# A change to a kernel

A Trainium2 kernel in raw Bass. Each change is traced through the code before it is run; then its result is given, and at the end why.

## The inputs

From the reference program:

~~~python
kernel_name = 'mk_perceiver_d1_seqx_r8_d3f6a2'
~~~

The reference program's inputs, by name, type and shape:

~~~text
x: float32 [1, 128, 512]
ctx_4096: float32 [1, 2048, 512]
mask_BxSxS2_ff0: float32 [1, 128, 2048]
L0_xattn_wq: float32 [512, 4096]
L0_xattn_wk: float32 [512, 1024]
L0_xattn_wv: float32 [512, 1024]
L0_xattn_wo: float32 [4096, 512]
L0_attn_in_proj_w: float32 [18560, 512]
L0_attn_conv_w: float32 [10240, 1, 4]
L0_attn_conv_b: float32 [10240]
L0_attn_dt_bias: float32 [128]
L0_attn_A_log: float32 [128]
L0_attn_D: float32 [128]
L0_attn_norm_weight: float32 [8192]
L0_attn_out_proj_w: float32 [512, 8192]
L0_ffn_weight_quantized: int32 [131072]
L0_ffn_weight_scales: float32 [512, 32]
L0_ffn_weight_zero_points: int32 [512, 32]
L0_ffn_bias: float32 [512]
~~~

## The kernel

This version passes the check below. Parts that the changes do not touch are left out, as marked.

~~~python
from contextlib import ExitStack
import numpy as np
import concourse.bass as bass
from concourse import mybir
F32 = mybir.dt.float32
F32R = mybir.dt.float32r
F16 = mybir.dt.float16
I32 = mybir.dt.int32
ALU = mybir.AluOpType
ACT = mybir.ActivationFunctionType
X_AXIS = mybir.AxisListType.X
P = 128
DM = 512
KC = DM // P
SK = 2048
KB = SK // 512
KT = SK // P
G = 8
HG = 4
# ... lines 20 to 31 left out
PAIRS = (slice(0, KC // 2), slice(KC // 2, KC))
HALF_STEPS = KT // 2
# ... lines 34 to 37 left out
SUM_STEPS = (1, 3)
LAST_SPREAD = 12
VALUE_TURN = 9
def at_least(eng, sem, count):
    if not isinstance(count, int) or count > 0:
        eng.wait_ge(sem, count)
def keep_wait_apart(eng):
    eng.nop(nofuse=True)
def build(nc, x, mask, ctx_t, rope_k_cos, rope_k_sin, rope_q_cos, rope_q_sin, wk, wv, wq, wo, w_dt, w_bc,
          w_hs, w_gate, w_out, conv_w, conv_b, dt_bias, a_log, d_skip, norm_w, q_packed, q_scale, q_zero,
          q_bias, out):
    with ExitStack() as whole:
        def sb(name, shape, dt=F32, scope=whole):
            return scope.enter_context(nc.sbuf_tensor(name, shape, dt))
        xres = sb("xres", [P, DM])
        for_q = ExitStack()
        qx_lo = sb("qx_lo", [P, KC, P], F32R, for_q)
        qx_hi = sb("qx_hi", [P, KC, P], F32R, for_q)
        for_q.close()
        xn = sb("xn", [P, DM])
        bias_bc = sb("bias_bc", [P, DM])
        xnT = sb("xnT", [P, KC, P])
        ident = sb("ident", [P, P])
        ones = sb("ones", [P, P])
        ones_r = sb("ones_r", [P, P], F32R)
        ident_r = sb("ident_r", [P, P], F32R)
        stats = sb("stats", [P, 2, 6])
        mean_var = sb("mean_var", [P, 2])
        var_eps = sb("var_eps", [P, 1])
        rstd = sb("rstd", [P, 1])
        half_neg = sb("half_neg", [P, 1])
# ... lines 69 to 74 stand in the diff
        v_lo = sb("v_lo", [P, KT, DH], F32R, attn)
        cos_k = sb("cos_k", [P, SK], F32, attn)
        sin_k = sb("sin_k", [P, SK], F32, attn)
        under_mask = ExitStack()
        high_23 = sb("high_23", [P, 2, SK], F16, under_mask)
        under_mask.close()
        mask_sb = sb("mask_sb", [P, SK], F32, attn)
        under_parts = ExitStack()
        high_01 = sb("high_01", [P, 2, SK], F16, under_parts)
        under_parts.close()
        pt_hi_01 = sb("pt_hi_01", [P, 2, 512], F32R, attn)
        pt_lo_01 = sb("pt_lo_01", [P, 2, 512], F32R, attn)
        third = ExitStack()
        sb("rope_a_first", [P, 512], F32, third)
# ... lines 89 to 91 left out
        third.close()
        to_turn = ExitStack()
        rope_a_r = sb("rope_a_r", [P, 2, 512], F32R, to_turn)
        rope_b_r = sb("rope_b_r", [P, 2, 512], F32R, to_turn)
        to_turn.close()
# ... lines 97 to 100 left out
        wqo_hi = sb("wqo_hi", [P, KC, 512], F32R, attn)
        under_weights = ExitStack()
        pt_hi_third = sb("pt_hi_third", [P, 512], F32R, under_weights)
        under_weights.close()
        wk_hi = sb("wk_hi", [P, KC, DH], F32R, attn)
        wv_hi = sb("wv_hi", [P, KC, DH], F32R, attn)
        arriving = ExitStack()
        wk_raw = sb("wk_raw", [P, KC, DH], F32, arriving)
        wv_raw = sb("wv_raw", [P, KC, DH], F32, arriving)
        wqo_raw = sb("wqo_raw", [P, KC, 512], F32, arriving)
        arriving.close()
        under_weights = ExitStack()
        pt_lo_third = sb("pt_lo_third", [P, 512], F32R, under_weights)
        under_weights.close()
        wk_lo = sb("wk_lo", [P, KC, DH], F32R, attn)
        wv_lo = sb("wv_lo", [P, KC, DH], F32R, attn)
        wqo_lo = sb("wqo_lo", [P, KC, 512], F32R, attn)
        pt_hi = [pt_hi_01[:, 0, :], pt_hi_01[:, 1, :], pt_hi_third[:, :]]
        pt_lo = [pt_lo_01[:, 0, :], pt_lo_01[:, 1, :], pt_lo_third[:, :]]
# ... lines 120 to 128 left out
        stage = ExitStack()
        ctx_raw = sb("ctx_raw", [P, KB, KC, 512], F32, stage)
        stage.close()
        output = ExitStack()
        attn_hi = sb("attn_hi", [P, HG, P], F32R, output)
        attn_lo = sb("attn_lo", [P, HG, P], F32R, output)
        output.close()
        turned = ExitStack()
        probs_r = sb("probs_r", [P, HG, SK], F32R, turned)
        turned.close()
        in_halves = ExitStack()
        halves = sb("halves", [P, HG, 2, SK], F16, in_halves)
        in_halves.close()
        probs = sb("probs", [P, HG, SK], F32, attn)
        attn.close()
        mam = ExitStack()
        arriving = ExitStack()
        w_gate_sb = sb("w_gate_sb", [P, 2, KC, 512], F32, arriving)
        arriving.close()
# ... lines 148 to 160 left out
        early = ExitStack()
        digits = sb("digits", [P, KC, DM // 2, 2], I32, early)
        early.close()
        early = ExitStack()
        levels = sb("levels", [P, KC, DM], F32, early)
        early.close()
        wT = sb("wT", [P, KC, DM], F32, mam)
        second_bc = ExitStack()
        w_bc_sb = sb("w_bc_sb", [P, 2, KC, 512], F32, second_bc)
        second_bc.close()
        w_out_lo = sb("w_out_lo", [P, 2, KC, 512], F32R, mam)
        weights = sb("weights", [P, KC, DM], F32, mam)
        last_y = ExitStack()
        y_last_hi = sb("y_last_hi", [P, 4, P], F32R, last_y)
        y_last_lo = sb("y_last_lo", [P, 4, P], F32R, last_y)
        last_y.close()
# ... lines 177 to 180 left out
        pre = ExitStack()
        bc_acc = sb("bc_acc", [P, 4 * BCC, P], F32, pre)
        bc_act = sb("bc_act", [P, 4 * BCC, P], F32, pre)
        pre.close()
# ... lines 185 to 194 left out
        to_turn = ExitStack()
        y_r = sb("y_r", [P, 2, 512], F32R, to_turn)
        to_turn.close()
        y = sb("y", [P, 2, 512], F32, mam)
        conv = sb("conv", [P, 2, 4, P], F32, mam)
        to_turn = ExitStack()
        hsT_r = sb("hsT_r", [P, 2, 4, P], F32R, to_turn)
        to_turn.close()
# ... lines 203 to 209 left out
        mam.close()
# ... lines 211 to 237 left out
        names = """consts_ready rounded_ready mask_in bias_in wk_in wv_in
            wq_in wo_in out_stored xres_half_added norm_stats norm_agg norm_eps norm_rstd xn_ready xnT_mm xnT_ready
            qx_hi_ready qx_lo_ready first_wq_hi first_wq_lo wq_hi_ready wq_lo_ready wo_hi_ready wo_lo_ready
            attn_hi_ready attn_lo_ready ctx_hi_ready ctx_lo_ready wk_hi_ready wk_lo_ready wv_hi_ready wv_lo_ready
            kproj_ready krope_mul krope_add k_hi_ready k_lo_ready qproj_ready qrope_mul qrope_add qT_mm qT_hi_ready
            qT_lo_ready vproj_ready v_copied vT_mm v_hi_ready v_lo_ready scores_ready scores_masked neg_max_ready
            probs_ready high_half_ready low_half_ready pv_step pT_mm pt_hi_ready pt_lo_ready pv_ready inv_sum_ready inv_hi_ready inv_lo_ready diag_ready
# ... lines 245 to 255 left out
        turned_high = [whole.enter_context(nc.semaphore(f"turned_high{i}")) for i in range(2)]
        turned_low = [whole.enter_context(nc.semaphore(f"turned_low{i}")) for i in range(2)]
# ... lines 258 to 262 left out
        def _(sp):
# ... lines 264 to 271 left out
            for i, two in enumerate(PAIRS):
                sp.dma_start(ctx_raw[:, 0, two, :], ctx_t[:, two, 0:512]).then_inc(first_ctx_in[i], 16)
            sp.dma_start(wqo_raw[:, :, :], wq[0]).then_inc(s["wq_in"], 16)
# ... lines 275 to 285 left out
            sp.wait_ge(s["qproj_ready"], 1)
            sp.dma_start(wqo_raw[:, :, :], wq[1]).then_inc(s["wq_in"], 16)
            sp.wait_ge(s["kproj_ready"], KB)
            sp.dma_start(wk_raw[:, :, :], wk[1]).then_inc(s["wk_in"], 16)
            sp.wait_ge(s["vproj_ready"], KB)
            sp.dma_start(wv_raw[:, :, :], wv[1]).then_inc(s["wv_in"], 16)
            def turn_low(g, h):
                sp.wait_ge(s["low_half_ready"], HG * g + h + 1)
                keep_wait_apart(sp)
                sp.dma_start_transpose(halves[:, h, 1, :].rearrange("p (t q) -> p t q", q=P), halves[:, h, 0, :])\
                    .then_inc(turned_low[h % 2], 16)
            def turn_high(g, h):
                sp.wait_ge(turned_low[h % 2], 32 * g + 16 * (h // 2 + 1))
                keep_wait_apart(sp)
                sp.dma_start_transpose(halves[:, h, 0, :].rearrange("p (t q) -> p t q", q=P), high_half[h])\
                    .then_inc(turned_high[h // 2], 16)
            def reload_mask(g):
# ... lines 303 to 310 stand in the diff
                turn_high(g, 1)
            def turn_last_heads(g):
                turn_low(g, 2)
                turn_low(g, 3)
                turn_high(g, 2)
                turn_high(g, 3)
            with sp.Fori(2, G) as g:
                turn_first_heads(g - 2)
                turn_last_heads(g - 2)
                reload_mask(g - 2)
                sp.wait_ge(s["pv_step"], KT * (g - 1) - 1)
                sp.dma_start(wk_raw[:, :, :], wk[g]).then_inc(s["wk_in"], 16)
                sp.wait_ge(s["vproj_ready"], KB * g)
                sp.dma_start(wv_raw[:, :, :], wv[g]).then_inc(s["wv_in"], 16)
                sp.wait_ge(s["oproj_ready"], HG * (g - 1))
                sp.dma_start(wqo_raw[:, :, :], wq[g]).then_inc(s["wq_in"], 16)
            turn_first_heads(G - 2)
            turn_last_heads(G - 2)
            reload_mask(G - 2)
            sp.wait_ge(s["oproj_ready"], HG * (G - 1))
            sp.dma_start(wqo_raw[:, :, :], wo[G - 1]).then_inc(s["wo_in"], 16)
# ... lines 332 to 334 left out
            sp.wait_ge(s["vproj_ready"], KB * G)
# ... lines 336 to 351 left out
            sp.wait_ge(s["scores_ready"], HG * KB * G)
# ... lines 353 to 390 left out
            for i, cols in enumerate(HALVES):
# ... lines 392 to 395 left out
        def _(pe):
# ... lines 397 to 400 left out
            def turn_identity(count, spare):
                for _ in range(count):
# ... lines 403 to 414 left out
            def project_k_block(g, b):
# ... lines 416 to 425 left out
                last.then_inc(s["kproj_ready"], 1)
            def project_q(g):
                if first_head(g):
                    pe.wait_ge(s["qx_lo_ready"], 1)
                for c in range(KC):
# ... lines 431 to 436 left out
                    last = pairs(oq_bank[:, :], qx_hi[:, c, :], qx_lo[:, c, :], wqo_hi[:, c, :], wqo_lo[:, c, :],
                                 c == 0, c == KC - 1)
                last.then_inc(s["qproj_ready"], 1)
# ... lines 440 to 486 left out
            def scores(g):
                pe.wait_ge(s["qT_lo_ready"], g + 1)
                for h in range(HG):
                    for b in range(KB):
                        j = KB * h + b
                        if h == 0:
                            if b in (0, KB - 1):
                                pe.wait_ge(s["xres_ready"], HG * g + 16 - HG + b // 3 + 1)
                            pe.wait_ge(s["k_lo_ready"], KB * g + b + 1)
# ... lines 496 to 498 left out
                        pairs(ring_a[b][:, :], qT_hi[:, h, :], qT_lo[:, h, :], k_hi[:, b * 512:(b + 1) * 512],
                              k_lo[:, b * 512:(b + 1) * 512], True, True).then_inc(s["scores_ready"], 1)
                    if h == 0:
                        transpose_v_block(g, KB - 1)
            def spread_inverse_sums(hi, lo):
                pe.matmul(oq_bank[:, :].rearrange("p (h t) -> p h t", h=HG), ones_r[:, :], hi, start=True, stop=False)
                pe.matmul(oq_bank[:, :].rearrange("p (h t) -> p h t", h=HG), ones_r[:, :], lo, start=False, stop=True)\
                    .then_inc(s["bcast_mm"], 1)
            def values(g, u):
                pair, step = u // HALF_STEPS, u % HALF_STEPS
                pe.wait_ge(s["pt_hi_ready"], KT * g + u + 1)
                pe.wait_ge(s["pt_lo_ready"], KT * g + u + 1)
                for j in range(2):
                    tile, cols = 2 * step + j, HALVES[j]
                    last = pairs(out_pair_bank[pair][:, 0:DM // 2], v_hi[:, tile, :], v_lo[:, tile, :],
                                 pt_hi[u % 3][:, cols], pt_lo[u % 3][:, cols], tile == 0, tile == KT - 1)
                last.then_inc(s["pv_step"], 1)
            def attend(g):
                project_v_block(g + 1, 1)
                project_v_block(g + 1, 2)
                for u in range(KT):
                    if u == HALF_STEPS:
                        pe.wait_ge(s["inverse_ready"], g + 1)
                    values(g, u)
                    if u == VALUE_TURN:
                        transpose_v_block(g + 1, 0)
                    if u == VALUE_TURN + 3:
                        transpose_v_block(g + 1, 1)
                project_v_block(g + 1, 3)
            def last_transpose(u):
                pair, tile = u // HALF_STEPS, 2 * (u % HALF_STEPS)
                if u == 0:
                    pe.wait_ge(s["probs_ready"], HG * (G - 1) + 2)
                    pe.wait_ge(s["v_lo_ready"], KB * G)
                elif u == HALF_STEPS:
                    pe.wait_ge(s["probs_ready"], HG * G - 1)
                    pe.wait_ge(s["last_exp"], KB)
                if u >= 2:
                    pe.wait_ge(s["pt_lo_ready"], KT * (G - 1) + u - 1)
                for j in range(4):
                    last = pe.transpose(ring_b[(u + 1) % 2][:, j * P:(j + 1) * P].bitcast(F32R),
                                        probs_r[:, 2 * pair + j % 2, (tile + j // 2) * P:(tile + j // 2 + 1) * P],
                                        ident_r[:, :])
                last.then_inc(s["pT_mm"], 1)
            def last_values(u):
                pair, step = u // HALF_STEPS, u % HALF_STEPS
                pe.wait_ge(s["pt_lo_ready"], KT * (G - 1) + u + 1)
                for j in range(2):
                    tile, cols = 2 * step + j, HALVES[j]
                    last = pairs(last_pv_bank[pair][:, 0:DM // 2], v_hi[:, tile, :], v_lo[:, tile, :],
                                 last_pt_hi[u % 3][:, cols], last_pt_lo[u % 3][:, cols], tile == 0,
                                 tile == KT - 1)
                if step == HALF_STEPS - 1:
                    last.then_inc(s["pv_ready"], 1)
            def last_project_out(pair, half):
                dst, cols = (oq_bank, bank[0])[half], HALVES[half]
                pe.wait_ge(s["attn_lo_ready"], 2 * (G - 1) + pair + 1)
                for h in (2 * pair, 2 * pair + 1):
                    last = pairs(dst[:, 0:DM // 2], attn_hi[:, h, :], attn_lo[:, h, :], wqo_hi[:, h, cols],
                                 wqo_lo[:, h, cols], h == 0, h == HG - 1)
                if pair == 1:
                    last.then_inc(s["half_mm"], 1)
            def attend_last():
                for u in range(KT):
                    if u == 2:
                        pe.wait_ge(s["scores_masked"], HG * KB * G - KB + 1)
# ... lines 565 to 572 left out
                last_values(KT - 2)
                pe.wait_ge(s["wo_lo_ready"], G)
                last_project_out(0, 0)
                last_values(KT - 1)
# ... lines 577 to 580 left out
            def project_out(g):
                pe.wait_ge(s["wo_lo_ready"], g + 1)
                pe.wait_ge(s["inverse_ready"], g + 1)
                for h in range(HG):
                    pe.wait_ge(s["attn_lo_ready"], 2 * g + h // 2 + 1)
                    pairs(head_out_bank[h][:, :], attn_hi[:, h, :], attn_lo[:, h, :], wqo_hi[:, h, :],
                          wqo_lo[:, h, :], True, True).then_inc(s["oproj_ready"], 1)
# ... lines 588 to 604 left out
            with pe.Fori(0, G - 1) as g:
# ... lines 606 to 610 left out
            scores(G - 1)
# ... lines 612 to 648 left out
            def last_out(i, half):
                n = CH // 2 - 1
                hi, lo = ((y_gT_hi, y_gT_lo), (y_last_hi, y_last_lo))[i]
# ... lines 652 to 655 left out
                for t in range(4):
                    pe.wait_ge(s["ygT_lo_ready"], 4 * (2 * n + i) + t + 1)
                    last = pairs(dst[:, 0:DM // 2], hi[:, t, :], lo[:, t, :], w_out_hi[:, i, t, cols],
# ... lines 659 to 739 left out
            for g in range(G):
# ... lines 741 to 756 left out
                                        ident[:, :])
                last.then_inc(s["wT_mm"], 1)
            pe.wait_ge(s["weights_ready"], 2)
            for c in range(KC):
                transpose_weights(c)
            transpose_norm(3)
            for dst, cols in zip((bank[5], bank[0]), HALVES):
                for c in range(KC):
                    pe.wait_ge(s["xnT_ready"], 2 + c // 2)
                    pe.wait_ge(s["wT_ready"], c + 1)
                    last = pe.matmul(dst[:, 0:DM // 2], xnT[:, c, :], wT[:, c, cols], start=c == 0, stop=c == KC - 1)
                last.then_inc(s["ffn_mm"], 1)
        @block.scalar
        def _(act):
# ... lines 771 to 779 stand in the diff
                               out_pair_bank[pair][:, 0:DM // 2], ACT.Copy).then_inc(s["attn_hi_ready"], 1)
            def q_high(g):
                act.wait_ge(s["qT_mm"], g + 1)
                act.activation(qT_hi[:, :, :].rearrange("p h t -> p (h t)"), ring_b[0][:, :], ACT.Copy)\
                    .then_inc(s["qT_hi_ready"], 1)
            def k_high(g, b):
                act.wait_ge(s["krope_add"], KB * g + b + 1)
                act.activation(k_hi[:, b * 512:(b + 1) * 512], rope_a[:, (b + 1) % 2, :], ACT.Copy)\
# ... lines 788 to 794 stand in the diff
                for h in range(HG):
                    act.wait_ge(s["neg_max_ready"], HG * g + h + 1)
                    act.activation(probs[:, h, :], probs[:, h, :], ACT.Exp, bias=neg_max[:, h:h + 1],
                                   accum_out=row_sum[:, h:h + 1]).then_inc(s["probs_ready"], 1)
                    act.wait_ge(s["probs_ready"], HG * g + h + 1)
                    if h == 2:
                        act.wait_ge(s["scores_masked"], HG * KB * (g + 1))
                    act.activation(high_half[h], probs[:, h, :], ACT.Copy, scale=HALF_SCALE)\
                        .then_inc(s["high_half_ready"], 1)
            def turned_high_parts(g):
                for u in range(KT):
                    pair, step = u // HALF_STEPS, u % HALF_STEPS
                    if step == 0:
                        act.wait_ge(turned_high[pair], 32 * (g + 1))
                    if u == 2:
                        act.wait_ge(s["kproj_ready"], KB * (g + 2))
                    if u >= 3:
                        act.wait_ge(s["pv_step"], KT * g + u - 2)
                    act.activation(pt_hi[u % 3].rearrange("p (t h q) -> p t h q", t=2, h=2),
                                   halves[:, 2 * pair:2 * pair + 2, 0, 2 * step * P:2 * (step + 1) * P]
                                   .rearrange("p h (t q) -> p t h q", t=2), ACT.Copy).then_inc(s["pt_hi_ready"], 1)
                    if u == SUM_STEPS[1]:
                        act.wait_ge(s["inv_sum_ready"], g + 1)
# ... lines 818 to 823 stand in the diff
                    if u == 7:
                        k_high(g + 1, 3)
                    if u == HALF_STEPS:
                        v_copy(g + 1, 1)
                    if u == HALF_STEPS + 2:
                        attn_high(g, 0)
                    if u == VALUE_TURN + 3:
                        v_high(g + 1, 0)
            def v_copy(g, b):
                act.wait_ge(s["vproj_ready"], KB * g + b + 1)
                act.wait_ge(s["krope_add"], KB * g + (KB - 1 if b == 0 else KB))
                if b >= 2:
                    act.wait_ge(s["vT_mm"], KB * g + b - 1)
                act.activation(rope_b[:, (b + 1) % 2, :], v_bank[b][:, :], ACT.Copy).then_inc(s["v_copied"], 1)
            def v_high(g, b):
                act.wait_ge(s["vT_mm"], KB * g + b + 1)
                act.activation(v_hi[:, 4 * b:4 * b + 4, :].rearrange("p t d -> p (t d)"), ring_b[b % 2][:, :],
                               ACT.Copy).then_inc(s["v_hi_ready"], 1)
# ... lines 842 to 853 left out
            def last_exps():
                for h in range(HG - 1):
                    act.wait_ge(s["neg_max_ready"], HG * (G - 1) + h + 1)
                    act.activation(probs[:, h, :], probs[:, h, :], ACT.Exp, bias=neg_max[:, h:h + 1],
                                   accum_out=row_sum[:, h:h + 1]).then_inc(s["probs_ready"], 1)
            def last_attn_high(pair):
                act.wait_ge(s["attn_out_ready"], pair + 1)
                act.activation(attn_hi[:, 2 * pair:2 * pair + 2, :].rearrange("p h t -> p (h t)"),
                               probs[:, 1, 256 * pair:256 * (pair + 1)], ACT.Copy).then_inc(s["attn_hi_ready"], 1)
            def last_pt_high():
                for u in range(KT):
                    if u == 2:
                        act.wait_ge(s["k_lo_ready"], KB * G)
                    if u % 2 == 1 and u // 2 < KB:
                        if u == 1:
                            act.wait_ge(s["neg_max_ready"], HG * G)
                        last_exp_block(u // 2)
                    act.wait_ge(s["pT_mm"], u + 1)
                    act.activation(last_pt_hi[u % 3], ring_b[(u + 1) % 2][:, :], ACT.Copy).then_inc(s["pt_hi_ready"], 1)
                    if u == LAST_SPREAD:
                        act.wait_ge(s["bcast_mm"], 1)
                        act.activation(probs[:, 2, 0:512], oq_bank[:, :], ACT.Copy).then_inc(s["bcast_ready"], 1)
                    if u == KT - 2:
                        last_attn_high(0)
            def ctx_high(b, pieces=slice(0, KC)):
                act.activation(ctx_hi[:, pieces, b * 512:(b + 1) * 512], ctx_raw[:, b, pieces, :], ACT.Copy)\
                    .then_inc(s["ctx_hi_ready"], 1)
            act.wait_ge(first_ctx_in[0], 16)
            ctx_high(0, PAIRS[0])
            act.wait_ge(s["xnT_mm"], 1)
            act.activation(qx_hi[:, :, :].rearrange("p c t -> p (c t)"), oq_bank[:, :], ACT.Copy)\
                .then_inc(s["qx_hi_ready"], 1)
            act.wait_ge(first_ctx_in[1], 16)
            ctx_high(0, PAIRS[1])
            act.wait_ge(s["wq_in"], 16)
            for two, done in zip(PAIRS, (s["first_wq_hi"], s["wq_hi_ready"])):
                act.activation(wqo_hi[:, two, :], wqo_raw[:, two, :], ACT.Copy).then_inc(done, 1)
            act.wait_ge(ctx_in[1], 16)
            ctx_high(1, PAIRS[0])
            ctx_high(1, PAIRS[1])
            def first_v_copy(b):
                act.wait_ge(s["vproj_ready"], b + 1)
                act.wait_ge(s["ctx_lo_ready"], 2 * b + 2)
                act.activation(first_v[b], first_v_bank[b][:, :], ACT.Copy).then_inc(s["v_copied"], 1)
            act.wait_ge(ctx_in[2], 16)
            ctx_high(2, PAIRS[0])
            ctx_high(2, PAIRS[1])
# ... lines 901 to 914 left out
            act.activation(rope_b[:, 0, :], first_v_bank[KB - 1][:, :], ACT.Copy).then_inc(s["v_copied"], 1)
            v_high(0, 2)
            with act.Fori(0, G - 1) as g:
# ... lines 918 to 923 left out
            v_high(G - 1, KB - 1)
# ... lines 925 to 928 left out
            act.activation(xnT[:, :, :].rearrange("p c t -> p (c t)"), oq_bank[:, :], ACT.Copy)\
                .then_inc(s["xnT_ready"], 1)
            act.wait_ge(s["xnT_ready"], 1)
            act.activation(xnT_hi[:, :, :], xnT[:, :, :], ACT.Copy).then_inc(s["xnT_hi_ready"], 1)
            act.wait_ge(s["small_in"], 112)
            act.activation(alog_bc[:, :], alog_bc[:, :], ACT.Exp).then_inc(s["neg_a"], 1)
            act.activation(same_step_bank[:, :].rearrange("p (h l) -> p h l", h=4),
                           ident[:, :].unsqueeze(1).broadcast_to([P, 4, P]), ACT.Copy).then_inc(s["same_step_ready"], 1)
# ... lines 937 to 940 left out
            for i in range(BCC):
# ... lines 942 to 950 left out
                if i == 2:
                    act.wait_ge(gate_in[0], 32)
                    act.activation(w_gate_hi[:, :, :], w_gate_sb[:, 0, :, :], ACT.Copy)\
# ... lines 954 to 959 left out
            def gate_high(n, i):
                act.wait_ge(gate_in[i], 16 * n + 32)
                act.activation(w_gate_hi[:, :, :], w_gate_sb[:, i, :, :], ACT.Copy).then_inc(s["gate_hi_ready"], 1)
            def out_high(n, i):
# ... lines 964 to 968 left out
                act.activation(w_out_hi[:, i, :, :], w_out_sb[:, i, :, :], ACT.Copy).then_inc(s["wout_hi_ready"], 1)
# ... lines 970 to 1026 left out
            act.activation(squares[:, :], hs_bank(0, 1)[:, :], ACT.Copy).then_inc(s["second_hs_copied"], 1)
# ... lines 1028 to 1036 left out
            def wT_copy(c):
                act.wait_ge(s["wT_mm"], c + 1)
                act.activation(wT[:, c, :], bank[1 + c][:, :], ACT.Copy).then_inc(s["wT_ready"], 1)
            for c in range(KC - 1):
                wT_copy(c)
            for half, cols in enumerate(HALVES):
                act.wait_ge(s["xnT_mm"], 3 + half)
                act.activation(xnT[:, PAIRS[half], :].rearrange("p c t -> p (c t)"),
                               (oq_bank, bank[6])[half][:, cols], ACT.Copy).then_inc(s["xnT_ready"], 1)
            wT_copy(KC - 1)
        @block.vector
        def _(dve):
# ... lines 1049 to 1052 left out
            def layer_norm(n, meanwhile=None):
# ... lines 1054 to 1058 left out
                dve.tensor_scalar(xn[:, :], xres[:, :], mean_var[:, 0:1], rstd[:, 0:1], ALU.subtract, ALU.mult)\
                    .then_inc(s["xn_ready"], 1)
            def k_rotate_part(g, b, part):
                blk, slot = slice(b * 512, (b + 1) * 512), (b + 1) % 2
                if part == 0:
                    dve.tensor_tensor(rope_a[:, slot, :], ring_a[b][:, :], cos_k[:, blk], ALU.mult)
                elif part == 1:
                    dve.tensor_tensor(rope_b[0:64, slot, :], ring_a[b][64:128, :], sin_k[64:128, blk], ALU.mult)
                elif part == 2:
                    dve.tensor_tensor(rope_b[64:128, slot, :], ring_a[b][0:64, :], sin_k[0:64, blk], ALU.mult)\
                        .then_inc(s["krope_mul"], 1)
                else:
                    dve.wait_ge(s["krope_mul"], KB * g + b + 1)
                    dve.tensor_tensor(rope_a[:, slot, :], rope_a[:, slot, :], rope_b[:, slot, :], ALU.add)\
                        .then_inc(s["krope_add"], 1)
            def k_rotate(g, b):
                dve.wait_ge(s["kproj_ready"], KB * g + b + 1)
                if b == 0 and not (isinstance(g, int) and g == 0):
                    dve.wait_ge(s["k_lo_ready"], KB * g)
                    dve.wait_ge(s["vT_mm"], KB * g)
                if b == 1:
                    dve.wait_ge(s["qT_mm"], g + 1)
                if b >= 2:
                    dve.wait_ge(s["k_lo_ready"], KB * g + b - 1)
                for part in range(4):
                    k_rotate_part(g, b, part)
            def q_rotate(g):
                dve.wait_ge(s["qproj_ready"], g + 1)
                q = oq_bank[:, :].rearrange("p (h two d) -> p h two d", h=HG, two=2)
                qb = rope_b[:, 0, :].rearrange("p (h two d) -> p h two d", h=HG, two=2)
# ... lines 1089 to 1097 left out
            def q_low(g):
                dve.wait_ge(s["qT_hi_ready"], g + 1)
                dve.tensor_tensor(qT_lo[:, :, :].rearrange("p h t -> p (h t)"), ring_b[0][:, :],
                                  qT_hi[:, :, :].rearrange("p h t -> p (h t)").bitcast(F32), ALU.subtract)\
                    .then_inc(s["qT_lo_ready"], 1)
            def low_half(g, h):
                dve.wait_ge(s["high_half_ready"], HG * g + h + 1)
                dve.scalar_tensor_tensor(halves[:, h, 0, :], probs[:, h, :], HALF_SCALE, high_half[h], ALU.mult,
                                         ALU.subtract).then_inc(s["low_half_ready"], 1)
            def q_and_k(g):
                low_half(g - 1, 0)
                low_half(g - 1, 1)
                k_rotate(g, 0)
# ... lines 1111 to 1113 left out
                k_rotate(g, 1)
            def v_low(g, b):
                dve.wait_ge(s["v_hi_ready"], KB * g + b + 1)
                dve.tensor_tensor(v_lo[:, 4 * b:4 * b + 4, :].rearrange("p t d -> p (t d)"), ring_b[b % 2][:, :],
                                  v_hi[:, 4 * b:4 * b + 4, :].rearrange("p t d -> p (t d)").bitcast(F32),
                                  ALU.subtract).then_inc(s["v_lo_ready"], 1)
# ... lines 1120 to 1123 left out
            def mask_scores(g):
                for h in range(HG):
                    for b in range(KB):
                        dve.wait_ge(s["mask_in"], 16 * (g + 1))
                        dve.wait_ge(s["scores_ready"], HG * KB * g + KB * h + b + 1)
                        keep_wait_apart(dve)
# ... lines 1130 to 1135 left out
                    if h == 0:
                        v_low(g, KB - 1)
                row_max(g, HG - 1)
            first_three, fourth = slice(0, HG - 1), slice(HG - 1, HG)
            def last_invert(heads, count):
                dve.reciprocal(inv_sum[:, heads], row_sum[:, heads]).then_inc(s["inv_sum_ready"], 1)
                dve.wait_ge(s["inv_sum_ready"], count)
            def last_split_inverse(heads, count):
                dve.tensor_scalar(inv_hi[:, heads], inv_sum[:, heads], 1.0, None, ALU.mult)\
                    .then_inc(s["inv_hi_ready"], 1)
                dve.wait_ge(s["inv_hi_ready"], count)
                dve.tensor_tensor(inv_lo[:, heads], inv_sum[:, heads], inv_hi[:, heads].bitcast(F32), ALU.subtract)\
# ... lines 1148 to 1152 left out
            def last_sums_step(t):
                if t == 2:
                    dve.wait_ge(s["probs_ready"], HG * G - 1)
                    last_invert(first_three, G)
# ... lines 1157 to 1163 left out
                if t == 8:
# ... lines 1165 to 1168 left out
                    last_invert(fourth, G + 1)
# ... lines 1170 to 1175 left out
            def last_scale_out(pair):
                two = slice(256 * pair, 256 * (pair + 1))
                dve.wait_ge(s["bcast_ready"], 1)
                dve.wait_ge(s["pv_ready"], 1 + pair)
                dve.tensor_tensor(probs[:, 1, two], last_pv_bank[pair][:, 0:DM // 2], probs[:, 2, two], ALU.mult)\
                    .then_inc(s["attn_out_ready"], 1)
            def last_attn_low(pair):
                two = slice(2 * pair, 2 * pair + 2)
                dve.wait_ge(s["attn_hi_ready"], 2 * (G - 1) + pair + 1)
                dve.tensor_tensor(attn_lo[:, two, :].rearrange("p h t -> p (h t)"),
                                  probs[:, 1, 256 * pair:256 * (pair + 1)],
                                  attn_hi[:, two, :].rearrange("p h t -> p (h t)").bitcast(F32), ALU.subtract)\
                    .then_inc(s["attn_lo_ready"], 1)
            def inverse_sums(g):
                dve.wait_ge(s["probs_ready"], HG * (g + 1))
# ... lines 1191 to 1221 stand in the diff
                    dve.tensor_tensor(last_pt_lo[t % 3], ring_b[(t + 1) % 2][:, :], last_pt_hi[t % 3].bitcast(F32),
                                      ALU.subtract)\
                        .then_inc(s["pt_lo_ready"], 1)
                    last_sums_step(t)
                    if t == KT - 3:
                        last_scale_out(0)
                    if t == KT - 2:
                        last_attn_low(0)
            def add_head(g, h):
                dve.wait_ge(s["oproj_ready"], HG * g + h + 1)
                dve.wait_ge(s["xres_ready"], 16 + HG * g + h)
                dve.scalar_tensor_tensor(xres[:, :], head_out_bank[h][:, :], inverse[:, h:h + 1], xres[:, :], ALU.mult,
                                         ALU.add).then_inc(s["xres_ready"], 1)
            def attn_low(g, pair):
                two = slice(2 * pair, 2 * pair + 2)
                dve.wait_ge(s["attn_hi_ready"], 2 * g + pair + 1)
                dve.tensor_tensor(attn_lo[:, two, :].rearrange("p h t -> p (h t)"), out_pair_bank[pair][:, 0:DM // 2],
                                  attn_hi[:, two, :].rearrange("p h t -> p (h t)").bitcast(F32), ALU.subtract)\
                    .then_inc(s["attn_lo_ready"], 1)
# ... lines 1241 to 1244 left out
            def ctx_low(b, i, pieces=slice(0, KC)):
                dve.wait_ge(s["ctx_hi_ready"], i)
                dve.tensor_tensor(ctx_lo[:, pieces, b * 512:(b + 1) * 512], ctx_raw[:, b, pieces, :],
                                  ctx_hi[:, pieces, b * 512:(b + 1) * 512].bitcast(F32), ALU.subtract)\
                    .then_inc(s["ctx_lo_ready"], 1)
            def first_k_rotate(b):
                dve.wait_ge(rope_k_in[b], 64 if b == 0 else 32)
                k_rotate(0, b)
            ctx_low(0, 1, PAIRS[0])
            dve.wait_ge(s["qx_hi_ready"], 1)
            dve.tensor_tensor(qx_lo[:, :, :].rearrange("p c t -> p (c t)"), oq_bank[:, :],
                              qx_hi[:, :, :].rearrange("p c t -> p (c t)").bitcast(F32), ALU.subtract)\
                .then_inc(s["qx_lo_ready"], 1)
            ctx_low(0, 2, PAIRS[1])
            for two, high, low in zip(PAIRS, ("first_wq_hi", "wq_hi_ready"), ("first_wq_lo", "wq_lo_ready")):
                dve.wait_ge(s[high], 1)
                dve.tensor_tensor(wqo_lo[:, two, :], wqo_raw[:, two, :], wqo_hi[:, two, :].bitcast(F32), ALU.subtract)\
                    .then_inc(s[low], 1)
            ctx_low(1, 3, PAIRS[0])
            ctx_low(1, 4, PAIRS[1])
            dve.wait_ge(rope_k_in[0], 64)
            q_rotate(0)
            ctx_low(2, 5, PAIRS[0])
            ctx_low(2, 6, PAIRS[1])
            first_k_rotate(0)
            q_low(0)
            first_k_rotate(1)
            ctx_low(3, 7)
            first_k_rotate(2)
            v_low(0, 0)
            first_k_rotate(3)
            v_low(0, 1)
            v_low(0, 2)
# ... lines 1278 to 1284 stand in the diff
                add_head(g, 1)
                add_head(g, 2)
                add_head(g, 3)
                v_low(g + 1, 2)
            def low_digits():
                dve.wait_ge(s["dequant_in"], 48)
                dve.tensor_scalar(digits[:, :, :, 0], packed[:, :, :], 15, None, ALU.bitwise_and)\
                    .then_inc(s["digits_ready"], 1)
            def high_digits():
                dve.tensor_scalar(digits[:, :, :, 1], packed[:, :, :], 4, None, ALU.arith_shift_right)\
                    .then_inc(s["digits_ready"], 1)
            def subtract_zeros(rows):
                dve.wait_ge(s["digits_ready"], 2)
                for o in rows:
                    dve.tensor_tensor(levels[:, o, :].rearrange("p (g k) -> p g k", g=QG),
                                      digits[:, o, :, :].rearrange("p (g k) two -> p g (k two)", g=QG),
                                      zero_sb[:, o, :].unsqueeze(2).broadcast_to([P, QG, DM // QG]), ALU.subtract)\
                        .then_inc(s["digits_off"], 1)
            mask_scores(G - 1)
# ... lines 1304 to 1306 left out
            for half, src in enumerate((oq_bank, bank[0])):
# ... lines 1308 to 1322 left out
            dve.tensor_tensor(xnT_lo[:, :, :], xnT[:, :, :], xnT_hi[:, :, :].bitcast(F32), ALU.subtract)\
# ... lines 1324 to 1377 left out
            def ygT_low(n, i, last_chunk=False):
                c = 2 * n + i
                for t in range(4):
                    if last_chunk or t == 0:
                        dve.wait_ge(s["ygT_hi_ready"], 4 * c + (2 * (t // 2 + 1) if last_chunk else 4))
                    hi, lo = (y_last_hi, y_last_lo) if last_chunk else (y_gT_hi, y_gT_lo)
                    dve.scalar_tensor_tensor(lo[:, t, :], ygT_bank(t, c)[:, t * P:(t + 1) * P],
                                             nw[:, bass.ds(4 * c + t, 1)], hi[:, t, :].bitcast(F32),
                                             ALU.mult, ALU.subtract).then_inc(s["ygT_lo_ready"], 1)
# ... lines 1387 to 1468 left out
            for half, src in enumerate((bank[6], bank[0])):
# ... lines 1470 to 1477 left out
            dve.tensor_scalar(xn[:, :], xres[:, :], mean_var[:, 0:1], None, ALU.subtract).then_inc(s["xn_ready"], 1)
            dve.wait_ge(s["xn_ready"], 3)
            dve.wait_ge(s["bias_in"], 16)
            dve.tensor_tensor(xres[:, :], xres[:, :], bias_bc[:, :], ALU.add).then_inc(s["ffn_bias"], 1)
            dve.wait_ge(s["ffn_bias"], 1)
            dve.wait_ge(s["norm_rstd"], 3)
            for half, src in enumerate((bank[5], bank[0])):
                cols = HALVES[half]
                dve.wait_ge(s["ffn_mm"], half + 1)
                dve.scalar_tensor_tensor(xres[:, cols], src[:, 0:DM // 2], rstd[:, 0:1], xres[:, cols], ALU.mult,
                                         ALU.add).then_inc(s["ffn_added"], 1)
        @block.gpsimd
        def _(pool):
            def norm_scale(n):
                pool.wait_ge(s["norm_agg"], n)
# ... lines 1493 to 1500 stand in the diff
                pool.tensor_tensor(lo[:, :, :], raw[:, :, :], hi[:, :, :].bitcast(F32), ALU.subtract)\
                    .then_inc(lo_done, 1)
            def k_low(g, blocks=range(KB)):
                for b in blocks:
                    blk = slice(b * 512, (b + 1) * 512)
                    pool.wait_ge(s["k_hi_ready"], KB * g + b + 1)
                    pool.tensor_tensor(k_lo[:, blk], rope_a[:, (b + 1) % 2, :], k_hi[:, blk].bitcast(F32),
                                       ALU.subtract)\
                        .then_inc(s["k_lo_ready"], 1)
            def split_wk(g):
# ... lines 1511 to 1522 stand in the diff
            pool.memset(ones[:, :], 1.0).then_inc(s["consts_ready"], 1)
            pool.wait_ge(s["consts_ready"], 2)
            pool.tensor_copy(ones_r[:, :], ones[:, :]).then_inc(s["rounded_ready"], 1)
            pool.affine_select(out=ident[:, :], in_=ones[:, :], compare_op=ALU.is_equal, fill=0.0, base=0,
                               pattern=[[-1, P]], channel_multiplier=1).then_inc(s["consts_ready"], 1)
            pool.wait_ge(s["consts_ready"], 3)
            pool.tensor_copy(ident_r[:, :], ident[:, :]).then_inc(s["rounded_ready"], 1)
            norm_scale(1)
            split_wk(0)
            split_wv(0)
            k_low(0)
            def split_wq(g):
                pool.wait_ge(s["wq_hi_ready"], g + 1)
                for two in PAIRS:
                    pool.tensor_tensor(wqo_lo[:, two, :], wqo_raw[:, two, :], wqo_hi[:, two, :].bitcast(F32),
                                       ALU.subtract).then_inc(s["wq_lo_ready"], 1)
            split_wk(1)
# ... lines 1540 to 1556 stand in the diff
                pool.tensor_tensor(w_out_lo[:, i, :, :], w_out_sb[:, i, :, :], w_out_hi[:, i, :, :].bitcast(F32),
                                   ALU.subtract).then_inc(s["wout_lo_ready"], 1)
            def gate_low(n, i):
                pool.wait_ge(s["gate_hi_ready"], 2 * n + i + 1)
                pool.tensor_tensor(w_gate_lo[:, i, :, :], w_gate_sb[:, i, :, :], w_gate_hi[:, :, :].bitcast(F32),
                                   ALU.subtract).then_inc(s["gate_lo_ready"], 1)
            def last_gate_low():
                pool.wait_ge(s["gate_hi_ready"], CH)
                for two in PAIRS:
                    pool.tensor_tensor(w_gate_lo[:, 1, two, :], w_gate_sb[:, 1, two, :],
                                       w_gate_hi[:, two, :].bitcast(F32), ALU.subtract).then_inc(s["last_gate_lo"], 1)
            def group_norm(n):
                pool.wait_ge(s["square_ready"], 2 * (n + 1))
                pool.tensor_tensor(ms[:, :], square_sum[:, 0:1], square_sum[:, 1:2], ALU.add).then_inc(s["ms_sum"], 1)
                pool.wait_ge(s["ms_sum"], n + 1)
                keep_wait_apart(pool)
# ... lines 1573 to 1580 left out
            pool.tensor_tensor(w_gate_lo[:, 0, :, :], w_gate_sb[:, 0, :, :], w_gate_hi[:, :, :].bitcast(F32),
                               ALU.subtract).then_inc(s["first_gate_lo"], 1)
# ... lines 1583 to 1617 left out
def _rope_tables():
    freq = _F(1.0) / _F(10000.0) ** (np.arange(0, DH, 2, dtype=_F) / _F(DH))
    angle = np.arange(SK, dtype=_F)[:, None] * freq[None, :].astype(_F)
# ... lines 1621 to 1625 left out
def kernel(**inputs):
# ... lines 1627 to 1632 left out
    gate_end, hs_end, bc_end = INTER, 2 * INTER, 2 * INTER + 2 * G * NS
    k_cos, k_sin, q_cos, q_sin = _rope_tables()
    laid = {
        "x": a["x"][0],
        "mask": a["mask_BxSxS2_ff0"][0],
        "ctx_t": a["ctx_4096"][0].T.reshape(KC, P, SK).transpose(1, 0, 2),
# ... lines 1639 to 1642 left out
        "wo": a["L0_xattn_wo"].reshape(G, HG, DH, DM).transpose(0, 2, 1, 3),
# ... lines 1644 to 1668 left out
~~~

## The check

Each version is built for the chip and then run in the instruction-level simulator with its race detector on. The run must end, and the outputs must be finite and agree with the reference within bounds. A version can fail by a data race, a semaphore race, a deadlock, NaN or inf, wrong values, a read of memory that it has not written, or a refusal by the build. The simulator fills memory that was never written with NaN and refuses most reads of bytes that still belong to an earlier tile. The race detector takes semaphore waits and drains, with what follows from them, as order. Queue order serves between TensorE's matmuls and transposes, except in the row-tile case below; on another engine it does not order a compute instruction's write after an earlier compute instruction's read, whatever the distance. It also counts as data races, when nothing orders them, two engines on one PSUM bank and 32-partition quadrant, reads included; two matmuls from different row tiles of one tiling mode into one bank and quadrant; and two Pool instructions in which different Q7 cores both read or both write the same 16 partitions, the cores being counted from each operand's start partition. A wait on an engine's compute instruction covers its earlier compute instructions. Most reads of SBUF or PSUM bytes last written under another tensor's name are refused, padding included.

## Change 1, to the kernel above

~~~diff
--- before.py
+++ after.py
@@ -69,6 +69,13 @@
         attn = ExitStack()
         ctx_hi = sb("ctx_hi", [P, KC, SK], F32R, attn)
         ctx_lo = sb("ctx_lo", [P, KC, SK], F32R, attn)
+        under_k = ExitStack()
+        sb("k_hi_first", [P, SK // 2], F32R, under_k)
+        wo_raw_first = sb("wo_raw_first", [P, 2, 512], F32, under_k)
+        sb("k_lo_first", [P, SK // 2], F32R, under_k)
+        wo_raw_last = sb("wo_raw_last", [P, 2, 512], F32, under_k)
+        under_k.close()
+        wo_raw = [wo_raw_first, wo_raw_last]
         k_hi = sb("k_hi", [P, SK], F32R, attn)
         k_lo = sb("k_lo", [P, SK], F32R, attn)
         v_hi = sb("v_hi", [P, KT, DH], F32R, attn)
@@ -303,8 +310,9 @@
                 sp.wait_ge(turned_high[1], 32 * (g + 1))
                 sp.dma_start(mask_sb[:, :], mask).then_inc(s["mask_in"], 16)
             def turn_first_heads(g):
-                sp.wait_ge(s["qproj_ready"], g + 2)
-                sp.dma_start(wqo_raw[:, :, :], wo[g]).then_inc(s["wo_in"], 16)
+                sp.wait_ge(s["scores_ready"], HG * KB * (g + 1))
+                for i, two in enumerate(PAIRS):
+                    sp.dma_start(wo_raw[i][:, :, :], wo[g, :, two, :]).then_inc(s["wo_in"], 16)
                 turn_low(g, 0)
                 turn_low(g, 1)
                 turn_high(g, 0)
@@ -771,9 +779,6 @@
             def wq_high(g):
                 act.wait_ge(s["wq_in"], 16 * (g + 1))
                 act.activation(wqo_hi[:, :, :], wqo_raw[:, :, :], ACT.Copy).then_inc(s["wq_hi_ready"], 1)
-            def wo_high(g):
-                act.wait_ge(s["wo_in"], 16 * (g + 1))
-                act.activation(wqo_hi[:, :, :], wqo_raw[:, :, :], ACT.Copy).then_inc(s["wo_hi_ready"], 1)
             def attn_high(g, pair):
                 act.wait_ge(s["pv_step"], KT * g + HALF_STEPS * (pair + 1))
                 act.activation(attn_hi[:, 2 * pair:2 * pair + 2, :].rearrange("p h t -> p (h t)"),
@@ -788,7 +793,6 @@
                     .then_inc(s["k_hi_ready"], 1)
             def q_and_k_high(g):
                 k_high(g, 0)
-                wo_high(g - 1)
                 q_high(g)
                 k_high(g, 1)
             def exps_and_halves(g):
@@ -818,6 +822,7 @@
                         act.activation(inverse[:, :], inv_sum, ACT.Copy, scale=1.0 / HALF_SCALE)\
                             .then_inc(s["inverse_ready"], 1)
                     if u == 2:
+                        act.wait_ge(s["wo_lo_ready"], g + 1)
                         k_high(g + 1, 2)
                     if u == 4:
                         v_copy(g + 1, 0)
@@ -1191,31 +1196,13 @@
                 if not (isinstance(g, int) and g == 0):
                     dve.wait_ge(s["qT_mm"], g + 2)
                 dve.reciprocal(inv_sum, row_sum[:, :]).then_inc(s["inv_sum_ready"], 1)
-            def turned_low_parts(g):
-                for u in range(KT):
-                    pair, step = u // HALF_STEPS, u % HALF_STEPS
-                    if step == 0:
-                        dve.wait_ge(turned_high[pair], 32 * (g + 1))
-                    if u == 2:
-                        dve.wait_ge(s["kproj_ready"], KB * (g + 2))
-                    if u >= 3:
-                        dve.wait_ge(s["pv_step"], KT * g + u - 2)
-                    dve.tensor_copy(pt_lo[u % 3].rearrange("p (t h q) -> p t h q", t=2, h=2),
-                                    halves[:, 2 * pair:2 * pair + 2, 1, 2 * step * P:2 * (step + 1) * P]
-                                    .rearrange("p h (t q) -> p t h q", t=2)).then_inc(s["pt_lo_ready"], 1)
-                    if u == SUM_STEPS[0]:
-                        inverse_sums(g)
-                    if u == 2:
-                        k_rotate(g + 1, 2)
-                        dve.wait_ge(s["k_lo_ready"], KB * (g + 1) + 2)
-                    if 3 <= u <= 6:
-                        k_rotate_part(g + 1, 3, u - 3)
-                    if u == 7:
-                        q_low(g + 1)
-                    if u == HALF_STEPS + 4:
-                        attn_low(g, 0)
-                    if u == VALUE_TURN + 4:
-                        v_low(g + 1, 0)
+            def rotations_and_lows(g):
+                k_rotate(g + 1, 2)
+                inverse_sums(g)
+                q_low(g + 1)
+                k_rotate(g + 1, 3)
+                attn_low(g, 0)
+                v_low(g + 1, 0)
             def last_low_parts():
                 for t in range(KT):
                     dve.wait_ge(s["pt_hi_ready"], KT * (G - 1) + t + 1)
@@ -1278,7 +1265,7 @@
             with dve.Fori(0, G - 1) as g:
                 mask_scores(g)
                 q_and_k(g + 1)
-                turned_low_parts(g)
+                rotations_and_lows(g)
                 attn_low(g, 1)
                 v_low(g + 1, 1)
                 add_head(g, 0)
@@ -1493,8 +1480,8 @@
                 pool.tensor_scalar(var_eps[:, :], mean_var[:, 1:2], EPS, None, ALU.add).then_inc(s["norm_eps"], 1)
                 pool.wait_ge(s["norm_eps"], n)
                 pool.tensor_tensor(rstd[:, :], var_eps[:, :], half_neg[:, :], ALU.pow).then_inc(s["norm_rstd"], 1)
-            def split_weight(raw, hi, lo, arrived, hi_done, lo_done, g):
-                pool.wait_ge(arrived, 16 * (g + 1))
+            def split_weight(raw, hi, lo, arrived, hi_done, lo_done, g, count=None):
+                pool.wait_ge(arrived, 16 * (g + 1) if count is None else count)
                 keep_wait_apart(pool)
                 pool.tensor_copy(hi[:, :, :], raw[:, :, :]).then_inc(hi_done, 1)
                 pool.wait_ge(hi_done, g + 1)
@@ -1511,12 +1498,35 @@
                 split_weight(wk_raw, wk_hi, wk_lo, s["wk_in"], s["wk_hi_ready"], s["wk_lo_ready"], g)
             def split_wv(g):
                 split_weight(wv_raw, wv_hi, wv_lo, s["wv_in"], s["wv_hi_ready"], s["wv_lo_ready"], g)
+            def wo_high(g):
+                pool.wait_ge(s["wo_in"], 32 * (g + 1))
+                pool.wait_ge(s["qproj_ready"], g + 2)
+                keep_wait_apart(pool)
+                for i, two in enumerate(PAIRS):
+                    last = pool.tensor_copy(wqo_hi[:, two, :], wo_raw[i][:, :, :])
+                last.then_inc(s["wo_hi_ready"], 1)
+            def turned_low_parts(g):
+                for u in range(KT):
+                    pair, step = u // HALF_STEPS, u % HALF_STEPS
+                    if step == 0:
+                        pool.wait_ge(turned_low[0], 32 * g + 16 * (pair + 1))
+                        pool.wait_ge(turned_low[1], 32 * g + 16 * (pair + 1))
+                    if u == 2:
+                        pool.wait_ge(s["kproj_ready"], KB * (g + 2))
+                    if u >= 3:
+                        pool.wait_ge(s["pv_step"], KT * g + u - 2)
+                    keep_wait_apart(pool)
+                    pool.tensor_copy(pt_lo[u % 3].rearrange("p (t h q) -> p t h q", t=2, h=2),
+                                     halves[:, 2 * pair:2 * pair + 2, 1, 2 * step * P:2 * (step + 1) * P]
+                                     .rearrange("p h (t q) -> p t h q", t=2)).then_inc(s["pt_lo_ready"], 1)
+                    if u == 2:
+                        k_low(g + 1, range(1, 3))
             def wo_low_quarters(g):
                 for h in range(HG):
                     if h == 0:
                         pool.wait_ge(s["wo_hi_ready"], g + 1)
-                    last = pool.tensor_tensor(wqo_lo[:, h, :], wqo_raw[:, h, :], wqo_hi[:, h, :].bitcast(F32),
-                                              ALU.subtract)
+                    last = pool.tensor_tensor(wqo_lo[:, h, :], wo_raw[h // 2][:, h % 2, :],
+                                              wqo_hi[:, h, :].bitcast(F32), ALU.subtract)
                     if h == HG - 1:
                         last.then_inc(s["wo_lo_ready"], 1)
             pool.memset(half_neg[:, :], -0.5).then_inc(s["consts_ready"], 1)
@@ -1540,17 +1550,22 @@
             split_wv(1)
             with pool.Fori(1, G - 1) as g:
                 split_wq(g)
+                wo_high(g - 1)
+                wo_low_quarters(g - 1)
                 k_low(g, range(1))
-                wo_low_quarters(g - 1)
-                k_low(g, range(1, KB))
+                turned_low_parts(g - 1)
+                k_low(g, range(3, KB))
                 pool.wait_ge(s["pv_step"], KT * g - 1)
                 split_wk(g + 1)
                 split_wv(g + 1)
             split_wq(G - 1)
+            wo_high(G - 2)
+            wo_low_quarters(G - 2)
             k_low(G - 1, range(1))
-            wo_low_quarters(G - 2)
-            k_low(G - 1, range(1, KB))
-            split_weight(wqo_raw, wqo_hi, wqo_lo, s["wo_in"], s["wo_hi_ready"], s["wo_lo_ready"], G - 1)
+            turned_low_parts(G - 2)
+            k_low(G - 1, range(3, KB))
+            split_weight(wqo_raw, wqo_hi, wqo_lo, s["wo_in"], s["wo_hi_ready"], s["wo_lo_ready"], G - 1,
+                         32 * (G - 1) + 16)
             norm_scale(2)
             def out_low(n, i):
                 pool.wait_ge(s["wout_hi_ready"], 2 * n + i + 1)
~~~

### Trace

1. The diff, in order.
   - Allocation: `under_k` puts `wo_raw_first` and `wo_raw_last` (4 KiB each) over the `k_hi`/`k_lo` area.
   - SP: the `wo[g]` load moves from `wqo_raw` to `wo_raw`, as two DMAs that give `wo_in` 32 per trip, after `scores_ready` instead of `qproj_ready`.
   - ACT: `wo_high` is removed, and `k_high(g + 1, 2)` now waits on `wo_lo_ready`.
   - DVE: `turned_low_parts` is replaced by `rotations_and_lows`.
   - Pool: it takes over `wo_high` and `turned_low_parts`, its `k_low` order changes, and the last `split_weight` gets the count 32 * 7 + 16.

2. Where does `wo_raw` land? `k_hi` is 2048 * 4 = 8192 bytes per partition. `k_hi_first` takes bytes 0..4095 and `wo_raw_first` 4096..8191, which is `k_hi` columns 1024..2047. `k_lo_first` takes 8192..12287 and `wo_raw_last` 12288..16383, the second half of `k_lo`. Nothing grows, because `under_k.close()` frees all four before `k_hi` is made.

3. Can the `wo` DMA overwrite K that is still being read? SP waits `scores_ready >= HG * KB * (g + 1)`: 16 for g = 0, 112 for g = 6. That is the last score matmul of group g, and it covers the earlier ones. The `k_low` reads of `k_hi` are behind the PE waits on `k_lo_ready`. The line `sp.wait_ge(s["scores_ready"], HG * KB * (g + 1))` closes it.

4. Can the next K overwrite `wo_raw` too early? ACT waits `wo_lo_ready >= g + 1` before `k_high(g + 1, 2)`, which writes columns 1024..1535; block 3 follows at u = 7. Pool writes `k_lo` block 2 only after `k_hi_ready` for that block, so after its own `wo_lo_ready`. Blocks 2 and 3 are rewritten under `k_hi` and `k_lo` before `scores(g + 1)` reads them, so the names are right.

5. `wo_in` counts: g = 0 gives 32, g = 6 gives 224, and the last load through `wqo_raw` gives 240 = 32 * 7 + 16. The next pair is issued only after a later `scores_ready`, so it cannot fill an earlier count. `wo_hi_ready` reaches 7 by `wo_high` and 8 by the last `split_weight`, which waits for G = 8. The counts agree.

6. `wqo_hi` and `wqo_lo` still hold wq until `project_q(g + 1)` ends. `pool.wait_ge(s["qproj_ready"], g + 2)` stands before the Pool writes. The next `wq` DMA waits on `oproj_ready`, and `project_out` waits on `wo_lo_ready`. No gap there.

7. Is there a cycle? Pool for group 0 runs `wo_high(0)`, `wo_low_quarters(0)`, `k_low(1, range(1))`, then u = 0, 1, 2, then blocks 1 and 2. Block 2 needs ACT's `k_high(1, 2)`, which needs `krope_add` from `k_rotate(1, 2)`, which needs only block 0 of `k_lo`. DVE's `k_rotate(1, 3)` needs block 1, which Pool gives after u = 2. ACT's u = 3 needs `pv_step` 1, which needs Pool's u = 0. No cycle appears in the printed lines; the waits in `project_k_block` and `transpose_v_block` are left out.

8. `pt_lo_ready` used to carry DVE progress to PE. Does `transpose_v_block(g + 1, 0)` still follow `q_low`, which reads `ring_b[0]`? `values(g, 9)` waits for `pt_hi` u = 9. ACT reaches that after `k_high(g + 1, 3)` at u = 7, which waits on `krope_add` of block 3, and DVE now issues that after `q_low`. So this order survives by way of ACT.

9. The removed block also held `dve.wait_ge(turned_high[pair], 32 * (g + 1))`. Its replacement is `turned_low[0]` and `turned_low[1]` at 32 * g + 16 * (pair + 1). For the source bytes this suffices: pair 0 reads `halves[:, 0:2, 1, ...]`, written by `turn_low(g, 0)` and `turn_low(g, 1)`. `turn_low(g, 2)` is issued after `turn_high(g, 0)` has waited for `turned_low[0] >= 32 * g + 16`, so two transposes do not fill one count.

10. Did the old wait also protect the destination? `under_parts` makes `high_01` as [P, 2, SK] F16, 2 * 2048 * 2 = 8192 bytes. After its close, `pt_hi_01` (2 * 512 * 4 = 4096 bytes) and `pt_lo_01` (4096 bytes) take that same place. Thus `high_01[:, 0, :]` is `pt_hi_01`, and `high_01[:, 1, :]` is exactly `pt_lo_01`. The list `high_half` is in a left-out line, but the shapes and the names `high_01` and `high_23` fix heads 0 and 1 in the first; either order of the two heads gives the same conclusion below.

11. Trace g = 0. ACT writes `high_half[1]`, DVE subtracts it, and SP issues `turn_low(0, 0)`, `turn_low(0, 1)`, `turn_high(0, 0)` and `turn_high(0, 1)`. The last waits `turned_low[1] >= 16` and then reads `high_half[1]` by DMA. Pool's u = 0 waits `turned_low[0] >= 16` and `turned_low[1] >= 16`, then writes `pt_lo[0] = pt_lo_01[:, 0, :]`, the first 2 KiB of those bytes; u = 1 writes the other 2 KiB. The Pool write and the DMA read are released by the same semaphore value.

12. Does another wait on Pool cover `turned_high[0]`? `wo_in` is issued before the turns of group 0. `qproj_ready` does not depend on them. `k_hi_ready` for block 0 of group 1 comes from `q_and_k_high`, ahead of the ACT wait on `turned_high`. The `kproj_ready` wait comes only at u = 2, and `pv_step` at u = 3. ACT's own `act.wait_ge(turned_high[pair], 32 * (g + 1))` guards only `pt_hi`. Nothing orders Pool's u = 0 or u = 1 after the DMA. The Trainium skill's DMA page says that completion is known only at the full semaphore increment, and Pool does not wait for that one.

13. The Pool copy itself is legal: fp16 in SBUF to F32R in SBUF, no PSUM operand, start partition 0 on both sides. `pt_lo[2]` over `wk_lo` keeps its `kproj_ready` wait.

14. Ranking: the allocation, counts and K overlay hold in the printed lines. Pool's writes of `pt_lo_01` against the transposing DMA that still reads `high_01` are unordered on every trip, first at g = 0. Overwritten high halves could also give wrong values or a read refused by name, but the missing order should be met first. The forecast is a data race.

Verdict before the run: it fails with a data race (chance of passing: 5 in 100).

### Result

The version failed with a data race.

~~~text
RaceCondition: Single-core race (core 0)
WRITE(pt_lo_01) without proper synchronization with prior op READ(high_01) that updates turned_high0 to 32, but this WRITE only waited on turned_high0 >= 0. The prior op is SDMA packets on HWDGE queue of SP (qSPDynamicHW) engines 0,1,2,3,4,5,6,7,8,9,10,11,12,13,14,15 (#28 on engine 0).
Prior Instruction I-121 :  SP DmaTransposeAnt out=[dt.float16@halves_set+4096:[[16384, 128], [128, 16], [1, 128]]] in=[dt.float16@high_01_set+2048:[[4096, 128], [1, 2048]]] tile_src_rows=16 tile_src_cols=128  update:S[turned_high0]+=16
Current Instruction I-3751 :  PL TensorCopy out=[dt.float32r@pt_lo_01_set:[[1024, 128], [1, 512]]] in=[dt.float16@halves_set+2048:[[16384, 128], [128, 2], [4096, 2], [1, 128]]]  update:S[pt_lo_ready]++1
~~~

## Trying a fix

Steps 10 to 12 found it. The prior op is `turn_high(0, 1)`: its source `high_01_set+2048` is the second 2048-element row, the bytes of `pt_lo_01`, and it brings `turned_high0` to 32. Pool's TensorCopy waited on `turned_high0 >= 0`. The repair must supply that wait at 32 * (g + 1) before u = 0.

~~~diff
--- before.py
+++ after.py
@@ -1512,4 +1512,6 @@
                         pool.wait_ge(turned_low[0], 32 * g + 16 * (pair + 1))
                         pool.wait_ge(turned_low[1], 32 * g + 16 * (pair + 1))
+                    if u == 0:
+                        pool.wait_ge(turned_high[0], 32 * (g + 1))
                     if u == 2:
                         pool.wait_ge(s["kproj_ready"], KB * (g + 2))
~~~

Both transposes that read `high_01` must complete before Pool's first `pt_lo` write, and u = 1 and later slots follow that wait. Pair 1 needs no such wait, since `high_23` lies under `mask_sb`. The count is ACT's own, and the next increments come only after `oproj_ready`, behind this wait. SP's high turns need nothing from Pool's copies, so no cycle appears. The main risk is a second race or a cycle through left-out PE waits. Chance of passing: 77 in 100.

The patched version passed the check.

The run confirms the wait at u = 0 and shows no second fault behind it; the patched version was not run on a chip. The patch cures the fault. It gives up only the start of Pool's first copies before the high turns of heads 0 and 1 are done. At u = 0 the two `turned_low` waits are now implied, while at `HALF_STEPS` the change's earlier release stays. The printed lines show no other place to mend.

## Why change 1 failed

The deciding rule is in the DMA page of the Trainium skill: only the full semaphore increment shows that a DMA is done. In the passing kernel the same copy on DVE stood behind `dve.wait_ge(turned_high[pair], 32 * (g + 1))`, which protected source and destination at once.

A chip would likely be harmed too (not run): Pool could overwrite the high half before the transpose has read it, which puts wrong values into `halves`.

The trace in hindsight. The forecast was right, and by the real cause. Steps 10 and 11 decided it, and they hold.

Step 10 rested on the left-out `high_half` list; the message settles it, placing head 1 in the second row of `high_01`. Step 12 relied on an order in ACT's loop whose body is left out; the message confirms that no other wait ordered Pool's write after the read. Step 7 was open on the left-out waits of `project_k_block` and `transpose_v_block`. The patched version keeps the new Pool order and ends, so no deadlock lay there in the simulator.

To carry over. When a copy moves to another engine with a new wait, check the wait against the bytes written as well as the bytes read: an engine's write over the source of a DMA must be ordered after that DMA's read, as by a wait for that DMA's full completion count, made by that engine itself or reached through another wait that follows from it.
